# A change to a kernel

A Trainium2 kernel in Tile for eight cores. Each change is traced through the code before it is run; then its result is given, and at the end why.

## The inputs

From the reference program:

~~~python
kernel_name = 'mk_decoder_preln_d1_seqx_r4_855813'
~~~

The reference program's inputs, by name, type and shape, before any split over the cores:

~~~text
x: bfloat16 [8, 112, 512]
ctx_512: bfloat16 [8, 375, 128]
L0_attn_Wq: bfloat16 [512, 512]
L0_attn_bq: bfloat16 [512]
L0_attn_Wk: bfloat16 [512, 512]
L0_attn_bk: bfloat16 [512]
L0_attn_Wv: bfloat16 [512, 512]
L0_attn_bv: bfloat16 [512]
L0_attn_Wo: bfloat16 [512, 512]
L0_attn_bo: bfloat16 [512]
L0_xattn_Wq: bfloat16 [512, 512]
L0_xattn_Wkv_expand: bfloat16 [1024, 128]
L0_xattn_Wout: bfloat16 [512, 512]
L0_ffn_w_gating: bfloat16 [2, 512, 2048]
L0_ffn_w_linear: bfloat16 [2048, 512]
~~~

## The kernel

This version passes the check below.

~~~python
import numpy as np
import ml_dtypes
from concourse import mybir
from concourse.libnrt import PhysicalAddress, get_dma_mask_from_physical, logical_to_physical_core_id
from concourse.kernels.custom_comms.operand import DstId, remote_transfer
A = mybir.AluOpType
F = mybir.ActivationFunctionType
BF = mybir.dt.bfloat16
F32 = mybir.dt.float32
F16 = mybir.dt.float16
I16 = mybir.dt.int16
ET = mybir.EngineType
T = 112
E = 512
SC = 1.0 / float(np.sqrt(32.0))
ALL = ("core_a", "core_b", "hbm")
def input_shard_spec():
    return {
        "x": (ALL, None, None),
        "ctx_512": (ALL, None, None),
        "L0_xattn_Wq": (("core_a", "core_b"), "hbm"),
        "L0_xattn_Wout": (("core_a", "core_b"), "hbm"),
        "L0_xattn_Wkv_expand": (ALL, None),
        "L0_ffn_w_gating": (None, None, ALL),
        "L0_ffn_w_linear": (ALL, None),
    }
def _consts():
    p = np.arange(128)
    bf = ml_dtypes.bfloat16
    eye = np.eye(128, dtype=np.float32)
    perm = np.zeros((128, 128), np.float16)
    perm[p, p ^ 1] = 1.0
    pos = np.arange(T, dtype=np.float32)[None, :]
    theta = np.power(np.float32(10000.0), -(((p % 32) // 2) * 2).astype(np.float32) / 32)[:, None]
    cos = np.cos(pos * theta).astype(np.float16)
    sin = (np.sin(pos * theta) * np.where(p % 2 == 0, 1.0, -1.0)[:, None]).astype(np.float16)
    q = p[:, None]
    k = np.arange(T)[None, :]
    m = np.where(k > q, -1e30, 0.0).astype(bf)
    mt = np.where(q > k, -1e30, 0.0).astype(bf)
    a = np.concatenate([eye.astype(np.float16).view(np.int16), eye.astype(bf).view(np.int16)], axis=1)
    b = np.concatenate([x.view(np.int16) for x in (perm, cos, sin)], axis=1)
    d = np.concatenate([x.view(np.int16) for x in ((-eye).astype(bf), m, mt)], axis=1)
    return [np.ascontiguousarray(t) for t in (a, b, d, eye)]
def kernel(tc, ins, outs):
    nc = tc.nc
    V, S, P, PE, SY = nc.vector, nc.scalar, nc.gpsimd, nc.tensor, nc.sync
    out = outs[0]
    tabs = _consts()
    ca_d, cb_d, cd_d, ce_d = [nc.inline_tensor(t, name=f"ctab_{i}") for i, t in enumerate(tabs)]
    with tc.sbuf_pool(name="sb", bufs=1) as sb, tc.psum_pool(name="ps", bufs=1) as psp:
        def bank(i, shape, dt=F32):
            return psp.tile(shape, dt, tag=f"b{i}", name=f"b{i}", bufs=1)
        xin = sb.tile([T, E], BF, name="xin")
        ca = sb.tile([128, tabs[0].shape[1]], I16, name="ca")
        cbt = sb.tile([128, tabs[1].shape[1]], I16, name="cbt")
        cdt = sb.tile([128, tabs[2].shape[1]], I16, name="cdt")
        i32 = sb.tile([128, 128], F32, name="i32")
        wq = sb.tile([128, 4, E], BF, name="wq")
        wk = sb.tile([128, 4, E], BF, name="wk")
        wv = [sb.tile([128, 2, E], BF, name=f"wv{i}") for i in range(2)]
        wo = sb.tile([128, 4, E], BF, name="wo")
        brow = sb.tile([128, E], BF, name="brow")
        sel = sb.tile([128, 4, T], F16, name="sel")
        ctx = sb.tile([T, 128], BF, name="ctx")
        xw_in = sb.tile([128, 5, 128], BF, name="xw_in")
        xw_raw = sb.tile([128, 5, 128], BF, name="xw_raw")
        g_raw = sb.tile([128, 2, 4, 256], BF, name="g_raw")
        l_raw = sb.tile([128, 2, E], BF, name="l_raw")
        g_q = [sb.tile([128, 2, 4, 128], BF, name=f"g_q{h}") for h in range(2)]
        l_q = [sb.tile([128, E], BF, name=f"l_q{h}") for h in range(2)]
        xw = sb.tile([128, 8, 5, 128], BF, name="xw")
        gw = [sb.tile([128, 8, 2, 4, 128], BF, name=f"gw{h}") for h in range(2)]
        lw = [sb.tile([128, 8, E], BF, name=f"lw{h}") for h in range(2)]
        fin = [sb.tile([T, 8, 256], BF, name=f"fin{i}") for i in range(2)]
        fo = [sb.tile([T, 256], BF, name=f"fo{i}") for i in range(2)]
        wz = sb.tile([128, E], F16, name="wz")
        mhalf = sb.tile([128, 1], F32, name="mhalf")
        scr = sb.tile([1, 1], F32, name="scr")
        v1 = sb.tile([T, 16, 33], F16, name="v1")
        v2 = sb.tile([T, 16, 33], F16, name="v2")
        ident, identb = ca[:, 0:128].bitcast(F16), ca[:, 128:256].bitcast(BF)
        perm = cbt[:, 0:128].bitcast(F16)
        cos, sin = cbt[:, 128:240].bitcast(F16), cbt[:, 240:352].bitcast(F16)
        negi = cdt[:, 0:128].bitcast(BF)
        mask, maskt = cdt[:, 128:240].bitcast(BF), cdt[:, 240:352].bitcast(BF)
        hs = [slice(0, 256), slice(256, 512)]
        def warm(b, n, cols=E):
            t = bank(b, [128, E])
            for _ in range(n):
                PE.matmul(t[:, 0:cols], lhsT=wz[:, 0:128], rhs=wz[:, 0:cols], start=True, stop=True)
        def ln_stats(srcs):
            n = len(srcs)
            st = sb.tile([T, n, V.BN_STATS_DIM], F32, name="st", bufs=3)
            mv = sb.tile([T, 2], F32, name="mv", bufs=3)
            ve = sb.tile([T, 1], F32, name="ve", bufs=3)
            rstd = sb.tile([T, 1], F32, name="rstd", bufs=3)
            for i, x in enumerate(srcs):
                V.bn_stats(out=st[:, i], in_=x)
            V.bn_aggr(out=mv[:], in_=st[:])
            V.tensor_scalar(out=ve[:], in0=mv[:, 1:2], scalar1=1e-5, scalar2=None, op0=A.add)
            P.tensor_tensor(out=rstd[:], in0=ve[:], in1=mhalf[0:T], op=A.pow)
            return mv[:, 0:1], rstd[:, 0:1]
        def center(xr, mean, name):
            xc = [sb.tile([T, 256], F16, name=f"{name}{i}") for i in range(2)]
            V.tensor_scalar(out=xc[0][:], in0=xr[0][:], scalar1=mean, scalar2=None, op0=A.subtract)
            S.activation(out=xc[1][:], in_=xr[1][:], func=F.Identity, bias=mean, scale=-1.0)
            return xc
        def transpose_signed(xc, dst, b0, b1):
            for i, b in enumerate((b0, b1)):
                tp = bank(b, [128, 2, T])
                for c in range(2):
                    PE.matmul(tp[:, c, :], lhsT=xc[i][:, c * 128:(c + 1) * 128], rhs=(identb, negi)[i][0:T, 0:T], start=True, stop=True)
                (V.tensor_copy if i == 0 else S.copy)(out=dst[:, 2 * i:2 * i + 2, :], in_=tp[:])
        def row_bcast(rstd, b):
            rb = bank(b, [128, T])
            PE.matmul(rb[:], lhsT=rstd.to_broadcast([T, 128]), rhs=i32[0:T, 0:T], start=True, stop=True)
            rbs = sb.tile([128, T], F32, name="rbs")
            S.copy(out=rbs[:], in_=rb[:])
            return rbs
        def transpose4(src, dst, b0, b1):
            for i, b in enumerate((b0, b1)):
                tp = bank(b, [128, 2, T], F16)
                for c in range(2):
                    cc_ = 2 * i + c
                    PE.transpose(tp[:, c, :], src[:, cc_ * 128:(cc_ + 1) * 128], ident[0:T, 0:T])
                (V.tensor_copy if i == 0 else S.copy)(out=dst[:, 2 * i:2 * i + 2, :], in_=tp[:])
        def qa(src, t1):
            V.tensor_scalar(out=t1.bitcast(I16), in0=src.bitcast(I16), scalar1=0x7F80, scalar2=0x0040, op0=A.bitwise_and, op1=A.bitwise_or)
            V.tensor_scalar(out=t1, in0=t1, scalar1=1.5 * 2 ** -6, scalar2=16.0, op0=A.max, op1=A.mult)
        def open_bank(b, m):
            t = bank(b, [T, 4, T])
            PE.matmul(t[:], lhsT=identb[0:T, 0:T], rhs=m[0:T].unsqueeze(1).to_broadcast([T, 4, T]), start=True, stop=False)
            return t
        def attend(sg, qt, kt, vt, pfx, tb, pb, ob, split, hooks):
            for c in range(4):
                for j in range(4):
                    PE.matmul(sg[j][:, c, :], lhsT=qt[32 * j:32 * j + 32, c, :], rhs=kt[32 * j:32 * j + 32, c, :], start=False, stop=(c == 3))
            nm = sb.tile([T, 16], BF, name="nm" + pfx)
            pt = sb.tile([T, 4, 4, T], F16, name="pt" + pfx)
            o = sb.tile([T, 4, 4, 32], F16, name="o" + pfx)
            tg = [None] * 4
            po = [None] * 2
            def open_t(js):
                for j in js:
                    tg[j] = open_bank(tb[j], maskt)
                for c in range(4):
                    for j in js:
                        PE.matmul(tg[j][:, c, :], lhsT=kt[32 * j:32 * j + 32, c, :], rhs=qt[32 * j:32 * j + 32, c, :], start=False, stop=False)
            def close_t(j):
                for c in range(4):
                    i = 4 * j + c
                    PE.matmul(tg[j][:, c, :], lhsT=nm[:, i:i + 1].to_broadcast([T, T]), rhs=negi[0:T, 0:T], start=False, stop=(c == 3))
                S.activation(out=pt[:, j], in_=tg[j][:], func=F.Exp, scale=SC)
            def pv(j):
                for c in range(4):
                    PE.matmul(po[j // 2][:, j % 2, c, :], lhsT=pt[:, j, c, :], rhs=vt[:, 4 * c + j, :], start=True, stop=True)
            def norm(half):
                rec = sb.tile([T, 2, 4], F32, name="rec" + pfx, bufs=2)
                V.reciprocal(out=rec[:], in_=po[half][:, :, :, 32])
                V.tensor_tensor(out=o[:, :, 2 * half:2 * half + 2, :].rearrange("p c j d -> p j c d"), in0=po[half][:, :, :, 0:32], in1=rec[:].unsqueeze(3).to_broadcast([T, 2, 4, 32]), op=A.mult)
            open_t(range(split))
            for j in range(4):
                V.tensor_reduce(out=nm[:, 4 * j:4 * j + 4], in_=sg[j][:], axis=mybir.AxisListType.X, op=A.max)
            hooks[0]()
            close_t(0)
            close_t(1)
            open_t(range(split, 4))
            close_t(2)
            close_t(3)
            for half in range(2):
                po[half] = bank(pb[half], [T, 2, 4, 33])
                pv(2 * half)
                pv(2 * half + 1)
                hooks[1 + half]()
                norm(half)
            hooks[3]()
            ot = sb.tile([128, 4, T], F16, name="ot" + pfx)
            transpose4(o[:].rearrange("p a b c -> p (a b c)"), ot, ob[0], ob[1])
            hooks[4]()
            return ot
        def w4(k):
            return ins[k][:, :].rearrange("(c p) e -> p c e", p=128)
        V.memset(brow[:], 0.0)
        V.memset(wz[:], 0.0)
        V.memset(mhalf[:], -0.5)
        P.memset(sel[:], 0.0)
        for i in range(4):
            P.memset(sel[32 * i:32 * i + 1, i, :], 1.0)
        V.memset(v1[:, :, 32:33], 1.0)
        V.memset(v2[:, :, 32:33], 1.0)
        P.memset(fin[0][:], 0.0)
        V.memset(fin[1][:], 0.0)
        def bias_load(i):
            S.dma_start(out=brow[32 * i:32 * i + 1, :], in_=ins["L0_attn_" + ("bq", "bk", "bv", "bo")[i]][None, :])
        S.dma_start(out=wq[:], in_=w4("L0_attn_Wq"))
        bias_load(0)
        bias_load(1)
        S.activation(out=scr[:], in_=mhalf[0:1], func=F.Exp)
        bias_load(2)
        bias_load(3)
        SY.dma_start(out=xin[:], in_=ins["x"][0])
        SY.dma_start(out=ca[:], in_=ca_d[:, :])
        SY.dma_start(out=wk[:], in_=w4("L0_attn_Wk"))
        SY.dma_start(out=cbt[:], in_=cb_d[:, :])
        SY.dma_start(out=xw_raw[:, 0:2, :], in_=ins["L0_xattn_Wq"][:, :].rearrange("o (c i) -> o c i", c=2))
        SY.dma_start(out=xw_raw[:, 2:4, :], in_=ins["L0_xattn_Wout"][:, :].rearrange("o (c i) -> o c i", c=2))
        SY.dma_start(out=xw_raw[:, 4, :], in_=ins["L0_xattn_Wkv_expand"][:, :])
        SY.dma_start(out=wv[0][:], in_=w4("L0_attn_Wv")[:, 0:2])
        SY.dma_start(out=cdt[:], in_=cd_d[:, :])
        SY.dma_start(out=wv[1][:], in_=w4("L0_attn_Wv")[:, 2:4])
        G = ins["L0_ffn_w_gating"]
        for i in range(2):
            SY.dma_start(out=g_raw[:, i], in_=G[i].rearrange("(c p) h -> p c h", p=128))
        SY.dma_start(out=l_raw[:], in_=ins["L0_ffn_w_linear"][:, :].rearrange("(h p) e -> p h e", p=128))
        SY.dma_start(out=ctx[:], in_=ins["ctx_512"][0, 0:T, :])
        SY.dma_start(out=wo[:], in_=w4("L0_attn_Wo"))
        SY.dma_start(out=i32[:], in_=ce_d[:, :])
        with tc.collective(replica_groups=[list(range(8))], shared_outs=[xw[:], gw[0][:], gw[1][:], lw[0][:], lw[1][:], fin[0][:], fin[1][:]], sems=7) as cc, \
                tc.manual_schedule(engines={ET.PE, ET.DVE, ET.Activation, ET.Pool}):
            rs = cc.sems
            t1s = {}
            def piece(k):
                if k[0] == "g":
                    _, h, i = k
                    return g_raw[:, i, :, h * 128:(h + 1) * 128], g_q[h][:, i]
                h = k[1]
                return l_raw[:, h].rearrange("p (a b) -> p a b", a=4), l_q[h][:].rearrange("p (a b) -> p a b", a=4)
            def wqa(*k):
                t1s[k] = sb.tile([128, 4, 128], BF, name="wq1", bufs=4)
                qa(piece(k)[0], t1s[k][:])
            def wqb(eng, *k):
                t2 = sb.tile([128, 4, 128], BF, name="wq2", bufs=4)
                src, dst = piece(k)
                eng.tensor_tensor(out=t2[:], in0=t1s[k][:], in1=src, op=A.add)
                eng.tensor_tensor(out=dst, in0=t2[:], in1=t1s[k][:], op=A.subtract)
            def send_g(h):
                cc.remote_dma_broadcast_einops(gw[h][:], g_q[h][:], remote_sem=rs[1 + h], repeat="R p a b c -> S p R a b c")
            def send_l(h):
                cc.remote_dma_broadcast_einops(lw[h][:], l_q[h][:], remote_sem=rs[3 + h], repeat="R p a -> S p R a")
            warm(5, 8)
            mean, rstd = ln_stats([xin[:]])
            xn = sb.tile([T, E], F16, name="xn1")
            V.tensor_scalar(out=xn[:], in0=xin[:], scalar1=mean, scalar2=rstd, op0=A.subtract, op1=A.mult)
            xt = sb.tile([128, 4, T], F16, name="xt1")
            transpose4(xn, xt, 0, 1)
            pqk = []
            for w, bi in ((wq, 0), (wk, 1)):
                pq = bank(2 + bi, [128, 4, T])
                for m in range(4):
                    PE.matmul(pq[:, m, :], lhsT=brow[:, m * 128:(m + 1) * 128], rhs=sel[:, bi, :], start=True, stop=False)
                    for c in range(4):
                        PE.matmul(pq[:, m, :], lhsT=w[:, c, m * 128:(m + 1) * 128], rhs=xt[:, c, :], start=False, stop=(c == 3))
                pqk.append(pq)
            cosb, sinb = [t.unsqueeze(1).to_broadcast([128, 4, T]) for t in (cos, sin)]
            m1 = [sb.tile([128, 4, T], F16, name=f"m1{i}") for i in range(2)]
            m2 = [sb.tile([128, 4, T], F16, name=f"m2{i}") for i in range(2)]
            qr = [sb.tile([128, 4, T], F16, name=f"qr{i}") for i in range(2)]
            ks = sb.tile([128, 4, T], F16, name="ks")
            V.tensor_tensor(out=m2[0][:], in0=pqk[0][:], in1=sinb, op=A.mult)
            V.tensor_tensor(out=m1[0][:], in0=pqk[0][:], in1=cosb, op=A.mult)
            S.copy(out=ks[:], in_=pqk[1][:])
            V.tensor_tensor(out=m2[1][:], in0=ks[:], in1=sinb, op=A.mult)
            V.tensor_tensor(out=m1[1][:], in0=ks[:], in1=cosb, op=A.mult)
            tw = bank(4, [128, 5, 128], BF)
            for i in range(5):
                PE.transpose(tw[:, i, :], xw_raw[:, i, :], identb)
            prq = bank("B", [128, 4, T])
            PE.matmul(prq[:], lhsT=perm, rhs=m2[0][:], start=True, stop=False)
            PE.matmul(prq[:], lhsT=ident, rhs=m1[0][:], start=False, stop=True)
            S.copy(out=qr[0][:], in_=prq[:])
            S.copy(out=xw_in[:], in_=tw[:])
            pvv = bank("A", [T, E])
            def vmm(lhsT, rhs, start, stop):
                PE.matmul(pvv[:], lhsT=lhsT, rhs=rhs, start=start, stop=stop)
            vmm(sel[:, 2, :], brow[:], True, False)
            for c in range(2):
                vmm(xt[:, c, :], wv[0][:, c, :], False, False)
            prk = [bank(5, [128, 2, T]), bank(0, [128, 2, T])]
            for op, mm, st in ((perm, m2[1], True), (ident, m1[1], False)):
                for i in range(2):
                    PE.matmul(prk[i][:], lhsT=op, rhs=mm[:, 2 * i:2 * i + 2], start=st, stop=not st)
            V.tensor_copy(out=qr[1][:, 0:2], in_=prk[0][:])
            S.copy(out=qr[1][:, 2:4], in_=prk[1][:])
            sg = [open_bank(b, mask) for b in (1, 2, 3, "B")]
            for c in range(2):
                vmm(xt[:, 2 + c, :], wv[1][:, c, :], False, c == 1)
            S.copy(out=v1[:, :, 0:32], in_=pvv[:].rearrange("p (a b) -> p a b", a=16))
            cc.remote_dma_broadcast_einops(xw[:], xw_in[:], remote_sem=rs[0], repeat="R p a b -> S p R a b")
            xr = []
            def h1():
                wqa("g", 0, 0)
                wqb(P, "g", 0, 0)
            def h3():
                wqa("g", 0, 1)
                xr.extend([bank("A", [T, 256]), bank("B", [T, 256])])
                for i in range(2):
                    PE.matmul(xr[i][:], lhsT=identb[0:T, 0:T], rhs=xin[:, hs[i]], start=True, stop=False, skip_group_check=True)
                    PE.matmul(xr[i][:], lhsT=sel[:, 3, :], rhs=brow[:, hs[i]], start=False, stop=False, skip_group_check=True)
                warm(0, 2)
            def h4():
                wqb(V, "g", 0, 1)
                send_g(0)
            no = lambda: None
            ot = attend(sg, qr[0], qr[1], v1, "a", (4, 5, 0, 1), (2, 3), (4, 5), 3, (no, h1, no, h3, h4))
            for i in range(2):
                for c in range(4):
                    PE.matmul(xr[i][:], lhsT=ot[:, c, :], rhs=wo[:, c, hs[i]], start=False, stop=(c == 3), skip_group_check=True)
            mean, rstd = ln_stats([xr[0][:], xr[1][:]])
            tcx = bank(0, [128, T], BF)
            PE.transpose(tcx[:], ctx[:], identb[0:T, 0:T])
            ctxt = sb.tile([128, T], BF, name="ctxt")
            S.copy(out=ctxt[:], in_=tcx[:])
            sg = [open_bank(b, mask) for b in (1, 2)]
            warm(3, 3)
            xc = center(xr, mean, "xc2")
            xt2 = sb.tile([128, 4, T], F16, name="xt2")
            transpose_signed(xc, xt2, 3, 4)
            rbs = row_bcast(rstd, 5)
            wqa("g", 1, 0)
            wqb(P, "g", 1, 0)
            wqa("g", 1, 1)
            wqb(P, "g", 1, 1)
            cc.wait_inc(rs[0], 16, acquire=[xw[:]])
            pk = bank(0, [128, 4, T])
            for m in range(4):
                PE.matmul(pk[:, m, :], lhsT=xw[:, m, 4, :], rhs=ctxt[:], start=True, stop=True)
            k2 = sb.tile([128, 4, T], F16, name="k2")
            S.copy(out=k2[:], in_=pk[:])
            q2 = sb.tile([128, 4, T], F16, name="q2")
            for i in range(2):
                pq = bank(3 + i, [128, 2, T])
                for mm in range(2):
                    m = 2 * i + mm
                    for c in range(4):
                        PE.matmul(pq[:, mm, :], lhsT=xw[:, 2 * m + c // 2, c % 2, :], rhs=xt2[:, c, :], start=(c == 0), stop=(c == 3))
                V.tensor_tensor(out=q2[:, 2 * i:2 * i + 2], in0=pq[:], in1=rbs[:].unsqueeze(1).to_broadcast([128, 2, T]), op=A.mult)
            pv2 = bank(5, [T, 4, 128])
            PE.matmul(pv2[:], lhsT=ctxt[:], rhs=xw[:, 4:8, 4, :], start=True, stop=True)
            S.copy(out=v2[:, :, 0:32], in_=pv2[:].rearrange("p a (b c) -> p (a b) c", b=4))
            sg += [open_bank(b, mask) for b in (0, 5)]
            def g1():
                wqa("l", 0)
                wqb(P, "l", 0)
                send_g(1)
                send_l(0)
            def g3():
                wqa("l", 1)
                warm(1, 2)
            def g4():
                wqb(V, "l", 1)
                send_l(1)
            ot2 = attend(sg, q2, k2, v2, "b", (3, 4, 1, 2), (0, 5), (3, 4), 2, (no, g1, no, g3, g4))
            S.activation(out=scr[:], in_=mhalf[0:1], func=F.Gelu_apprx_tanh)
            xwo = xw[:].rearrange("p (m two) a b -> p m two a b", two=2)
            for i in range(2):
                for c in range(4):
                    PE.matmul(xr[i][:].rearrange("p (a b) -> p a b", a=2), lhsT=ot2[:, c, :], rhs=xwo[:, 2 * i:2 * i + 2, c // 2, 2 + c % 2, :], start=False, stop=(c == 3), skip_group_check=True)
            mean, rstd = ln_stats([xr[0][:], xr[1][:]])
            warm(2, 7)
            xc = center(xr, mean, "xc3")
            u1 = [sb.tile([T, 256], F16, name=f"u1{i}") for i in range(2)]
            u2 = [sb.tile([T, 256], F16, name=f"u2{i}") for i in range(2)]
            xq = [sb.tile([T, 256], F16, name=f"xq{i}") for i in range(2)]
            for i in range(2):
                V.tensor_scalar(out=xc[i][:], in0=xc[i][:], scalar1=rstd, scalar2=None, op0=A.mult)
            for i in range(2):
                V.tensor_scalar(out=u1[i][:].bitcast(I16), in0=xc[i][:].bitcast(I16), scalar1=0x7C00, scalar2=None, op0=A.bitwise_and)
            for i in range(2):
                V.tensor_scalar(out=u1[i][:], in0=u1[i][:], scalar1=2.0 ** -6, scalar2=1.5 * 2 ** 7, op0=A.max, op1=A.mult)
            for i in range(2):
                V.tensor_tensor(out=u2[i][:], in0=u1[i][:], in1=xc[i][:], op=A.add)
            for i in range(2):
                V.tensor_tensor(out=xq[i][:], in0=u2[i][:], in1=u1[i][:], op=A.subtract)
            warm(3, 4)
            xt3 = sb.tile([128, 4, T], F16, name="xt3")
            transpose_signed(xq, xt3, 0, 1)
            for h in range(2):
                cc.wait_inc(rs[1 + h], 16, acquire=[gw[h][:]])
            for h in range(2):
                cc.wait_inc(rs[3 + h], 16, acquire=[lw[h][:]])
            grp = [(0, 0, 4), (0, 4, 4), (1, 0, 4), (1, 4, 2), (1, 6, 2)]
            gb = [(2, 3), (4, 5), (0, 1), (2, 3), (4, 5)]
            aqs = []
            def lin(n, i):
                h, a0, na = grp[n]
                for a in range(na):
                    PE.matmul(xr[i][:], lhsT=aqs[n][:, a, :], rhs=lw[h][:, a0 + a, hs[i]], start=False, stop=(n == 4 and a == na - 1), skip_group_check=True)
            for n, (h, a0, na) in enumerate(grp):
                pg, pf = [bank(b, [128, na, T]) for b in gb[n]]
                for i, pp in ((0, pg), (1, pf)):
                    for a in range(na):
                        for c in range(4):
                            PE.matmul(pp[:, a, :], lhsT=gw[h][:, a0 + a, i, c, :], rhs=xt3[:, c, :], start=(c == 0), stop=(c == 3))
                gl, ac, t1, t2 = [sb.tile([128, na, T], BF, name=f"{nm}{na}", bufs=2) for nm in ("gl", "ac", "fa", "fb")]
                aq = sb.tile([128, na, T], BF, name=f"aq{n}")
                S.activation(out=gl[:], in_=pg[:], func=F.Gelu_apprx_tanh)
                if n < 3:
                    fb = sb.tile([128, na, T], BF, name="ff", bufs=2)
                    S.copy(out=fb[:], in_=pf[:])
                    V.tensor_tensor(out=ac[:], in0=fb[:], in1=gl[:], op=A.mult)
                else:
                    V.tensor_tensor(out=ac[:], in0=pf[:], in1=gl[:], op=A.mult)
                qa(ac[:], t1[:])
                V.tensor_tensor(out=t2[:], in0=t1[:], in1=ac[:], op=A.add)
                (P if n < 2 else V).tensor_tensor(out=aq[:], in0=t2[:], in1=t1[:], op=A.subtract)
                aqs.append(aq)
                if n == 3:
                    lin(0, 0)
                    lin(0, 1)
            lin(1, 0)
            lin(1, 1)
            for n in (2, 3, 4):
                lin(n, 0)
            V.tensor_copy(out=fo[0][:], in_=xr[0][:])
            for n in (2, 3, 4):
                lin(n, 1)
            S.copy(out=fo[1][:], in_=xr[1][:])
            for arm in tc.SwitchCoreId([ET.Pool], n=256):
                rank = arm.logical % 8
                me = arm.pa.phys
                node = [logical_to_physical_core_id(lg, arm.node_id_4, trn_type="TRN2") for lg in range(128)]
                first = arm.logical % 128 - rank
                dst = node[first]
                pa = PhysicalAddress.from_phys(dst)
                total = sum(bin(get_dma_mask_from_physical(node[first + r], dst)).count("1") for r in range(8))
                for i in range(2):
                    cc.remote_dma_fused([remote_transfer(
                        dst_ids=[DstId(rid=pa.rid, pnc=pa.pnc)], dma_engine_mask=get_dma_mask_from_physical(me, dst),
                        remote_sem=rs[5 + i].sem, src=fo[i][:], dst=fin[i][:, rank, :])])
                if rank == 0:
                    for i in range(2):
                        cc.wait_inc(rs[5 + i], total, acquire=[fin[i][:]])
        for i in range(2):
            (SY, S)[i].dma_start(out=out[:, :, hs[i]].rearrange("b t e -> t b e"), in_=fin[i][:])
~~~

## The check

Each version is built for the chip and then run in the instruction-level simulator with its race detector on. The run must end, and the outputs must be finite and agree with the reference within bounds. A version can fail by a data race, a semaphore race, a deadlock, NaN or inf, wrong values, a read of memory that it has not written, or a refusal by the build. The simulator fills memory that was never written with NaN and refuses most reads of bytes that still belong to an earlier tile. Tile gives a tile its slot at its first write; tiles of one tag take their slots in the order in which the code first writes them, while other ready work may be reordered; a deadlock over slots is found when the kernel is built.

## Change 1, to the kernel above

~~~diff
--- before.py
+++ after.py
@@ -60,8 +60,8 @@
         wk = sb.tile([128, 4, E], BF, name="wk")
         wv = [sb.tile([128, 2, E], BF, name=f"wv{i}") for i in range(2)]
         wo = sb.tile([128, 4, E], BF, name="wo")
-        brow = sb.tile([128, E], BF, name="brow")
-        sel = sb.tile([128, 4, T], F16, name="sel")
+        brow = [sb.tile([128, E], BF, name=f"brow{i}") for i in range(2)]
+        sel = sb.tile([128, 2, T], F16, name="sel")
         ctx = sb.tile([T, 128], BF, name="ctx")
         xw_in = sb.tile([128, 5, 128], BF, name="xw_in")
         xw_raw = sb.tile([128, 5, 128], BF, name="xw_raw")
@@ -132,21 +132,26 @@
             t = bank(b, [T, 4, T])
             PE.matmul(t[:], lhsT=identb[0:T, 0:T], rhs=m[0:T].unsqueeze(1).to_broadcast([T, 4, T]), start=True, stop=False)
             return t
-        def attend(sg, qt, kt, vt, pfx, tb, pb, ob, split, hooks):
-            for c in range(4):
-                for j in range(4):
-                    PE.matmul(sg[j][:, c, :], lhsT=qt[32 * j:32 * j + 32, c, :], rhs=kt[32 * j:32 * j + 32, c, :], start=False, stop=(c == 3))
+        def attend(sg, qt, kt, vt, pfx, tb, pb, ob, hooks):
             nm = sb.tile([T, 16], BF, name="nm" + pfx)
             pt = sb.tile([T, 4, 4, T], F16, name="pt" + pfx)
             o = sb.tile([T, 4, 4, 32], F16, name="o" + pfx)
             tg = [None] * 4
             po = [None] * 2
+            def mm_s(js):
+                for c in range(4):
+                    for j in js:
+                        PE.matmul(sg[j][:, c, :], lhsT=qt[32 * j:32 * j + 32, c, :], rhs=kt[32 * j:32 * j + 32, c, :], start=False, stop=(c == 3))
+            def mm_t(js):
+                for c in range(4):
+                    for j in js:
+                        PE.matmul(tg[j][:, c, :], lhsT=kt[32 * j:32 * j + 32, c, :], rhs=qt[32 * j:32 * j + 32, c, :], start=False, stop=False)
             def open_t(js):
                 for j in js:
                     tg[j] = open_bank(tb[j], maskt)
-                for c in range(4):
-                    for j in js:
-                        PE.matmul(tg[j][:, c, :], lhsT=kt[32 * j:32 * j + 32, c, :], rhs=qt[32 * j:32 * j + 32, c, :], start=False, stop=False)
+            def maxes(js):
+                for j in js:
+                    V.tensor_reduce(out=nm[:, 4 * j:4 * j + 4], in_=sg[j][:], axis=mybir.AxisListType.X, op=A.max)
             def close_t(j):
                 for c in range(4):
                     i = 4 * j + c
@@ -159,15 +164,7 @@
                 rec = sb.tile([T, 2, 4], F32, name="rec" + pfx, bufs=2)
                 V.reciprocal(out=rec[:], in_=po[half][:, :, :, 32])
                 V.tensor_tensor(out=o[:, :, 2 * half:2 * half + 2, :].rearrange("p c j d -> p j c d"), in0=po[half][:, :, :, 0:32], in1=rec[:].unsqueeze(3).to_broadcast([T, 2, 4, 32]), op=A.mult)
-            open_t(range(split))
-            for j in range(4):
-                V.tensor_reduce(out=nm[:, 4 * j:4 * j + 4], in_=sg[j][:], axis=mybir.AxisListType.X, op=A.max)
-            hooks[0]()
-            close_t(0)
-            close_t(1)
-            open_t(range(split, 4))
-            close_t(2)
-            close_t(3)
+            hooks[0](mm_s, mm_t, open_t, close_t, maxes)
             for half in range(2):
                 po[half] = bank(pb[half], [T, 2, 4, 33])
                 pv(2 * half)
@@ -181,26 +178,25 @@
             return ot
         def w4(k):
             return ins[k][:, :].rearrange("(c p) e -> p c e", p=128)
-        V.memset(brow[:], 0.0)
         V.memset(wz[:], 0.0)
+        V.memset(brow[0][:], 0.0)
         V.memset(mhalf[:], -0.5)
+        V.memset(brow[1][:], 0.0)
         P.memset(sel[:], 0.0)
-        for i in range(4):
+        for i in range(2):
             P.memset(sel[32 * i:32 * i + 1, i, :], 1.0)
         V.memset(v1[:, :, 32:33], 1.0)
         V.memset(v2[:, :, 32:33], 1.0)
         P.memset(fin[0][:], 0.0)
         V.memset(fin[1][:], 0.0)
-        def bias_load(i):
-            S.dma_start(out=brow[32 * i:32 * i + 1, :], in_=ins["L0_attn_" + ("bq", "bk", "bv", "bo")[i]][None, :])
-        S.dma_start(out=wq[:], in_=w4("L0_attn_Wq"))
-        bias_load(0)
-        bias_load(1)
+        def bias_load(eng, i):
+            eng.dma_start(out=brow[i // 2][32 * (i % 2):32 * (i % 2) + 1, :], in_=ins["L0_attn_" + ("bq", "bk", "bv", "bo")[i]][None, :])
+        SY.dma_start(out=xin[:], in_=ins["x"][0])
+        SY.dma_start(out=wq[:], in_=w4("L0_attn_Wq"))
+        bias_load(S, 0)
+        SY.dma_start(out=ca[:], in_=ca_d[:, :])
+        bias_load(S, 1)
         S.activation(out=scr[:], in_=mhalf[0:1], func=F.Exp)
-        bias_load(2)
-        bias_load(3)
-        SY.dma_start(out=xin[:], in_=ins["x"][0])
-        SY.dma_start(out=ca[:], in_=ca_d[:, :])
         SY.dma_start(out=wk[:], in_=w4("L0_attn_Wk"))
         SY.dma_start(out=cbt[:], in_=cb_d[:, :])
         SY.dma_start(out=xw_raw[:, 0:2, :], in_=ins["L0_xattn_Wq"][:, :].rearrange("o (c i) -> o c i", c=2))
@@ -208,14 +204,14 @@
         SY.dma_start(out=xw_raw[:, 4, :], in_=ins["L0_xattn_Wkv_expand"][:, :])
         SY.dma_start(out=wv[0][:], in_=w4("L0_attn_Wv")[:, 0:2])
         SY.dma_start(out=cdt[:], in_=cd_d[:, :])
+        bias_load(SY, 2)
+        bias_load(SY, 3)
         SY.dma_start(out=wv[1][:], in_=w4("L0_attn_Wv")[:, 2:4])
         G = ins["L0_ffn_w_gating"]
         for i in range(2):
             SY.dma_start(out=g_raw[:, i], in_=G[i].rearrange("(c p) h -> p c h", p=128))
-        SY.dma_start(out=l_raw[:], in_=ins["L0_ffn_w_linear"][:, :].rearrange("(h p) e -> p h e", p=128))
+        SY.dma_start(out=wo[:], in_=w4("L0_attn_Wo"))
         SY.dma_start(out=ctx[:], in_=ins["ctx_512"][0, 0:T, :])
-        SY.dma_start(out=wo[:], in_=w4("L0_attn_Wo"))
-        SY.dma_start(out=i32[:], in_=ce_d[:, :])
         with tc.collective(replica_groups=[list(range(8))], shared_outs=[xw[:], gw[0][:], gw[1][:], lw[0][:], lw[1][:], fin[0][:], fin[1][:]], sems=7) as cc, \
                 tc.manual_schedule(engines={ET.PE, ET.DVE, ET.Activation, ET.Pool}):
             rs = cc.sems
@@ -248,7 +244,7 @@
             for w, bi in ((wq, 0), (wk, 1)):
                 pq = bank(2 + bi, [128, 4, T])
                 for m in range(4):
-                    PE.matmul(pq[:, m, :], lhsT=brow[:, m * 128:(m + 1) * 128], rhs=sel[:, bi, :], start=True, stop=False)
+                    PE.matmul(pq[:, m, :], lhsT=brow[0][:, m * 128:(m + 1) * 128], rhs=sel[:, bi, :], start=True, stop=False)
                     for c in range(4):
                         PE.matmul(pq[:, m, :], lhsT=w[:, c, m * 128:(m + 1) * 128], rhs=xt[:, c, :], start=False, stop=(c == 3))
                 pqk.append(pq)
@@ -273,36 +269,52 @@
             pvv = bank("A", [T, E])
             def vmm(lhsT, rhs, start, stop):
                 PE.matmul(pvv[:], lhsT=lhsT, rhs=rhs, start=start, stop=stop)
-            vmm(sel[:, 2, :], brow[:], True, False)
             for c in range(2):
-                vmm(xt[:, c, :], wv[0][:, c, :], False, False)
-            prk = [bank(5, [128, 2, T]), bank(0, [128, 2, T])]
+                vmm(xt[:, c, :], wv[0][:, c, :], c == 0, False)
+            sg = [open_bank(b, mask) for b in (0, 1, 5)]
+            prk = [bank(2 + i, [128, 2, T]) for i in range(2)]
             for op, mm, st in ((perm, m2[1], True), (ident, m1[1], False)):
                 for i in range(2):
                     PE.matmul(prk[i][:], lhsT=op, rhs=mm[:, 2 * i:2 * i + 2], start=st, stop=not st)
             V.tensor_copy(out=qr[1][:, 0:2], in_=prk[0][:])
             S.copy(out=qr[1][:, 2:4], in_=prk[1][:])
-            sg = [open_bank(b, mask) for b in (1, 2, 3, "B")]
-            for c in range(2):
-                vmm(xt[:, 2 + c, :], wv[1][:, c, :], False, c == 1)
-            S.copy(out=v1[:, :, 0:32], in_=pvv[:].rearrange("p (a b) -> p a b", a=16))
+            sg.append(open_bank("B", mask))
+            S.dma_start(out=l_raw[:], in_=ins["L0_ffn_w_linear"][:, :].rearrange("(h p) e -> p h e", p=128))
+            S.dma_start(out=i32[:], in_=ce_d[:, :])
             cc.remote_dma_broadcast_einops(xw[:], xw_in[:], remote_sem=rs[0], repeat="R p a b -> S p R a b")
             xr = []
+            def h0(mm_s, mm_t, open_t, close_t, maxes):
+                open_t([0])
+                mm_s(range(4))
+                mm_t([0])
+                maxes(range(4))
+                for c in range(2):
+                    vmm(xt[:, 2 + c, :], wv[1][:, c, :], False, False)
+                vmm(sel[:, 0, :], brow[1][:], False, True)
+                S.copy(out=v1[:, :, 0:32], in_=pvv[:].rearrange("p (a b) -> p a b", a=16))
+                open_t([1, 2])
+                close_t(0)
+                mm_t([1, 2])
+                close_t(1)
+                open_t([3])
+                mm_t([3])
+                close_t(2)
+                close_t(3)
             def h1():
                 wqa("g", 0, 0)
                 wqb(P, "g", 0, 0)
-            def h3():
-                wqa("g", 0, 1)
                 xr.extend([bank("A", [T, 256]), bank("B", [T, 256])])
                 for i in range(2):
                     PE.matmul(xr[i][:], lhsT=identb[0:T, 0:T], rhs=xin[:, hs[i]], start=True, stop=False, skip_group_check=True)
-                    PE.matmul(xr[i][:], lhsT=sel[:, 3, :], rhs=brow[:, hs[i]], start=False, stop=False, skip_group_check=True)
+                    PE.matmul(xr[i][:], lhsT=sel[:, 1, :], rhs=brow[1][:, hs[i]], start=False, stop=False, skip_group_check=True)
+            def h3():
+                wqa("g", 0, 1)
                 warm(0, 2)
             def h4():
                 wqb(V, "g", 0, 1)
                 send_g(0)
             no = lambda: None
-            ot = attend(sg, qr[0], qr[1], v1, "a", (4, 5, 0, 1), (2, 3), (4, 5), 3, (no, h1, no, h3, h4))
+            ot = attend(sg, qr[0], qr[1], v1, "a", (4, 2, 3, 0), (1, 5), (2, 3), (h0, h1, no, h3, h4))
             for i in range(2):
                 for c in range(4):
                     PE.matmul(xr[i][:], lhsT=ot[:, c, :], rhs=wo[:, c, hs[i]], start=False, stop=(c == 3), skip_group_check=True)
@@ -312,21 +324,25 @@
             ctxt = sb.tile([128, T], BF, name="ctxt")
             S.copy(out=ctxt[:], in_=tcx[:])
             sg = [open_bank(b, mask) for b in (1, 2)]
-            warm(3, 3)
+            cc.wait_inc(rs[0], 16, acquire=[xw[:]])
+            pk = bank(0, [128, 4, T])
+            for m in range(4):
+                PE.matmul(pk[:, m, :], lhsT=xw[:, m, 4, :], rhs=ctxt[:], start=True, stop=True)
+            pv2 = bank(5, [T, 4, 128])
+            PE.matmul(pv2[:], lhsT=ctxt[:], rhs=xw[:, 4:8, 4, :], start=True, stop=True)
+            warm(3, 2)
             xc = center(xr, mean, "xc2")
+            k2 = sb.tile([128, 4, T], F16, name="k2")
+            S.copy(out=k2[:], in_=pk[:])
             xt2 = sb.tile([128, 4, T], F16, name="xt2")
             transpose_signed(xc, xt2, 3, 4)
-            rbs = row_bcast(rstd, 5)
+            rbs = row_bcast(rstd, 0)
+            S.copy(out=v2[:, :, 0:32], in_=pv2[:].rearrange("p a (b c) -> p (a b) c", b=4))
+            sg.append(open_bank(5, mask))
             wqa("g", 1, 0)
             wqb(P, "g", 1, 0)
             wqa("g", 1, 1)
             wqb(P, "g", 1, 1)
-            cc.wait_inc(rs[0], 16, acquire=[xw[:]])
-            pk = bank(0, [128, 4, T])
-            for m in range(4):
-                PE.matmul(pk[:, m, :], lhsT=xw[:, m, 4, :], rhs=ctxt[:], start=True, stop=True)
-            k2 = sb.tile([128, 4, T], F16, name="k2")
-            S.copy(out=k2[:], in_=pk[:])
             q2 = sb.tile([128, 4, T], F16, name="q2")
             for i in range(2):
                 pq = bank(3 + i, [128, 2, T])
@@ -335,10 +351,23 @@
                     for c in range(4):
                         PE.matmul(pq[:, mm, :], lhsT=xw[:, 2 * m + c // 2, c % 2, :], rhs=xt2[:, c, :], start=(c == 0), stop=(c == 3))
                 V.tensor_tensor(out=q2[:, 2 * i:2 * i + 2], in0=pq[:], in1=rbs[:].unsqueeze(1).to_broadcast([128, 2, T]), op=A.mult)
-            pv2 = bank(5, [T, 4, 128])
-            PE.matmul(pv2[:], lhsT=ctxt[:], rhs=xw[:, 4:8, 4, :], start=True, stop=True)
-            S.copy(out=v2[:, :, 0:32], in_=pv2[:].rearrange("p a (b c) -> p (a b) c", b=4))
-            sg += [open_bank(b, mask) for b in (0, 5)]
+            sg.append(open_bank(0, mask))
+            warm(3, 1)
+            def g0(mm_s, mm_t, open_t, close_t, maxes):
+                mm_s(range(4))
+                open_t([0])
+                mm_t([0])
+                maxes(range(4))
+                open_t([1])
+                close_t(0)
+                mm_t([1])
+                open_t([2])
+                close_t(1)
+                mm_t([2])
+                open_t([3])
+                mm_t([3])
+                close_t(2)
+                close_t(3)
             def g1():
                 wqa("l", 0)
                 wqb(P, "l", 0)
@@ -350,7 +379,7 @@
             def g4():
                 wqb(V, "l", 1)
                 send_l(1)
-            ot2 = attend(sg, q2, k2, v2, "b", (3, 4, 1, 2), (0, 5), (3, 4), 2, (no, g1, no, g3, g4))
+            ot2 = attend(sg, q2, k2, v2, "b", (3, 4, 1, 2), (0, 5), (3, 4), (g0, g1, no, g3, g4))
             S.activation(out=scr[:], in_=mhalf[0:1], func=F.Gelu_apprx_tanh)
             xwo = xw[:].rearrange("p (m two) a b -> p m two a b", two=2)
             for i in range(2):
@@ -362,8 +391,8 @@
             u1 = [sb.tile([T, 256], F16, name=f"u1{i}") for i in range(2)]
             u2 = [sb.tile([T, 256], F16, name=f"u2{i}") for i in range(2)]
             xq = [sb.tile([T, 256], F16, name=f"xq{i}") for i in range(2)]
-            for i in range(2):
-                V.tensor_scalar(out=xc[i][:], in0=xc[i][:], scalar1=rstd, scalar2=None, op0=A.mult)
+            V.tensor_scalar(out=xc[0][:], in0=xc[0][:], scalar1=rstd, scalar2=None, op0=A.mult)
+            S.activation(out=xc[1][:], in_=xc[1][:], func=F.Copy, scale=rstd)
             for i in range(2):
                 V.tensor_scalar(out=u1[i][:].bitcast(I16), in0=xc[i][:].bitcast(I16), scalar1=0x7C00, scalar2=None, op0=A.bitwise_and)
             for i in range(2):
@@ -386,7 +415,9 @@
                 h, a0, na = grp[n]
                 for a in range(na):
                     PE.matmul(xr[i][:], lhsT=aqs[n][:, a, :], rhs=lw[h][:, a0 + a, hs[i]], start=False, stop=(n == 4 and a == na - 1), skip_group_check=True)
-            for n, (h, a0, na) in enumerate(grp):
+            acts = []
+            def gate(n):
+                h, a0, na = grp[n]
                 pg, pf = [bank(b, [128, na, T]) for b in gb[n]]
                 for i, pp in ((0, pg), (1, pf)):
                     for a in range(na):
@@ -395,23 +426,49 @@
                 gl, ac, t1, t2 = [sb.tile([128, na, T], BF, name=f"{nm}{na}", bufs=2) for nm in ("gl", "ac", "fa", "fb")]
                 aq = sb.tile([128, na, T], BF, name=f"aq{n}")
                 S.activation(out=gl[:], in_=pg[:], func=F.Gelu_apprx_tanh)
+                ff = pf
                 if n < 3:
-                    fb = sb.tile([128, na, T], BF, name="ff", bufs=2)
-                    S.copy(out=fb[:], in_=pf[:])
-                    V.tensor_tensor(out=ac[:], in0=fb[:], in1=gl[:], op=A.mult)
-                else:
-                    V.tensor_tensor(out=ac[:], in0=pf[:], in1=gl[:], op=A.mult)
-                qa(ac[:], t1[:])
+                    ff = sb.tile([128, na, T], BF, name="ff", bufs=2)
+                    S.copy(out=ff[:], in_=pf[:])
+                acts.append((ff, gl, ac, t1, t2))
+                aqs.append(aq)
+            def act_mul(n):
+                ff, gl, ac, t1, t2 = acts[n]
+                V.tensor_tensor(out=ac[:], in0=ff[:], in1=gl[:], op=A.mult)
+            def act_and(n):
+                ff, gl, ac, t1, t2 = acts[n]
+                V.tensor_scalar(out=t1[:].bitcast(I16), in0=ac[:].bitcast(I16), scalar1=0x7F80, scalar2=0x0040, op0=A.bitwise_and, op1=A.bitwise_or)
+            def act_max(n):
+                t1 = acts[n][3]
+                V.tensor_scalar(out=t1[:], in0=t1[:], scalar1=1.5 * 2 ** -6, scalar2=16.0, op0=A.max, op1=A.mult)
+            def act_add(n):
+                ff, gl, ac, t1, t2 = acts[n]
                 V.tensor_tensor(out=t2[:], in0=t1[:], in1=ac[:], op=A.add)
-                (P if n < 2 else V).tensor_tensor(out=aq[:], in0=t2[:], in1=t1[:], op=A.subtract)
-                aqs.append(aq)
+            def act_sub(eng, n):
+                ff, gl, ac, t1, t2 = acts[n]
+                eng.tensor_tensor(out=aqs[n][:], in0=t2[:], in1=t1[:], op=A.subtract)
+            for n in range(5):
+                gate(n)
+                if n < 3:
+                    act_mul(n)
+                    act_and(n)
+                    act_max(n)
+                    act_add(n)
+                    act_sub(P, n)
                 if n == 3:
                     lin(0, 0)
-                    lin(0, 1)
-            lin(1, 0)
-            lin(1, 1)
-            for n in (2, 3, 4):
-                lin(n, 0)
+            act_mul(3)
+            act_and(3)
+            act_max(3)
+            act_mul(4)
+            act_add(3)
+            act_and(4)
+            act_sub(V, 3)
+            act_max(4)
+            act_add(4)
+            act_sub(V, 4)
+            for n, i in ((1, 0), (0, 1), (1, 1), (2, 0), (3, 0), (4, 0)):
+                lin(n, i)
             V.tensor_copy(out=fo[0][:], in_=xr[0][:])
             for n in (2, 3, 4):
                 lin(n, 1)
~~~

### Trace

1. The hunks in order.
 - `brow` becomes two tiles; `sel` shrinks to `[128, 2, T]`.
 - `attend` loses `split`. Its matmuls, maxes and opens become closures, ordered by `hooks[0]`.
 - The memsets are reordered. `wq` moves to the SY queue, biases 2 and 3 move to SY, and `wo` goes ahead of `ctx`.
 - The q/k bias matmuls read `brow[0]`.
 - The v bias matmul moves to the end of the `pvv` group. `sg` opens banks 0, 1, 5, B and `prk` takes banks 2, 3. `l_raw` and `i32` load on the S queue.
 - `h0` is new, and the `xr` opening moves from `h3` to `h1`. Attention "a" uses tb (4,2,3,0), pb (1,5), ob (2,3).
 - The `rs[0]` wait, `pk` and `pv2` move up. `row_bcast` takes bank 0, and `g0` is new.
 - One `xc` scaling goes to the Scalar engine as Copy.
 - The gate loop is split into stages, with `n=2`'s subtraction on Pool and the `lin` calls reordered.

2. Bias rows: does each selector meet its own bias? `brow[i // 2][32 * (i % 2)...]` puts bq in `brow[0]` row 0, bk in `brow[0]` row 32, bv in `brow[1]` row 0 and bo in `brow[1]` row 32. The memset `sel[32 * i:32 * i + 1, i, :]` for i = 0, 1 puts ones at row 0 of slice 0 and row 32 of slice 1. The q and k loop uses `sel[:, bi, :]` with `brow[0]`: rows 0 and 32. `vmm(sel[:, 0, :], brow[1][:], False, True)` picks bv, and `sel[:, 1, :]` with `brow[1]` picks bo. The other rows of both tiles are zeroed by `V.memset(brow[0][:], 0.0)` and `V.memset(brow[1][:], 0.0)` before the loads. All four match.

3. The `pvv` group in bank A. Its first matmul has start when `c == 0`; the second, the two from `h0` and the bias matmul have start False, and the last has stop. The Trainium skill's PSUM page says a start clears only its own bank on the quadrants written. In between, PE starts go to banks 0, 1, 5, 2, 3, B and 4, never A. The sum is therefore whole: four K-chunks and a bias. `S.copy` to `v1` follows, ahead of the first `pv`.

4. Slots before attention "a": does any first write wait for a reader issued later?
 - Bank 0: transpose output, copied by V before `sg[0]`.
 - Bank 1: transpose output, copied by S.
 - Bank 5: the warm tile only.
 - Banks 2, 3 for `prk`: `pqk[0]` is read by two V products and `pqk[1]` by `S.copy(out=ks...)`, all issued earlier.
 - Bank B for `sg[3]`: `prq` was copied to `qr[0]`.
Every earlier reader stands above the new write.

5. `h0`, slot by slot. `open_t([0])` takes bank 4, whose `tw` was copied to `xw_in`. `mm_s(range(4))` fills banks 0, 1, 5, B; `maxes` reads all four. `open_t([1, 2])` takes banks 2, 3 after both `qr[1]` copies. `close_t(0)` needs `nm` columns 0..3, from the first max. `open_t([3])` takes bank 0 after that same max. `mm_t([3])` precedes `close_t(3)`, so each `tg[j]` gets mask, four scores, four shifts, then exp. `po[0]` takes bank 1 and `po[1]` bank 5, both after their maxes. `h1` opens `xr` in A, after the `v1` copy, and in B, after the fourth max. `warm(0, 2)` follows the exp of `tg[3]`. The output transposes in banks 2, 3 follow the exps of `tg[1]`, `tg[2]`. No cycle here.

6. Could row-tiled score matmuls of different row groups collide in one bank? The inner loop runs j over 32-row slices, but bank `sg[j]` or `tg[j]` only ever receives row group j, besides the full-height opening and closing matmuls. Each row tile keeps its own PSUM tile, so that question closes.

7. Between the attentions.
 - `tcx` in bank 0 follows the warm tile and is read by `S.copy` to `ctxt`; `pk` in bank 0 then follows that copy.
 - `pv2` in bank 5 follows `norm(1)`.
 - `warm(3, 2)` follows the copy out of transpose bank 3.
 - `transpose_signed` takes 3 and 4; bank 4's last tile was `tg[0]`, read by its exp.
 - `row_bcast(rstd, 0)` follows `S.copy(out=k2...)`.
 - `sg.append(open_bank(5, mask))` follows the `v2` copy; `pq` takes 3, 4 after the V and S copies.
 - `sg.append(open_bank(0, mask))` follows the `rbs` copy.
The list order is banks 1, 2, 5, 0, indexed 0..3.

8. `g0` with tb (3,4,1,2). Bank 3 follows the one-matmul warm tile, bank 4 follows `pq`, read by V into `q2`. `open_t([2])` in bank 1 follows the max of `sg[0]`; `open_t([3])` in bank 2 follows the max of `sg[1]`. `po` takes bank 0 (`sg[3]`, reduced) and bank 5 (`sg[2]`, reduced). `ob` 3, 4 follow the exps of `tg[0]`, `tg[1]`. Order holds for all eight.

9. The earlier `cc.wait_inc(rs[0], 16, acquire=[xw[:]])`: can it block its own producer on some core? Each core issues `remote_dma_broadcast_einops(xw[:], ...)` before `attend` "a", well above the wait, and the Pool pow for `rstd` also stands above it. The wait now precedes the `g 1` quantisation, which no peer's `xw` send needs. All reads of `xw`, `pk` first, remain below it. The count 16 and its sends are unaltered.

10. The moved loads. `l_raw` is first read in `g1` and `i32` in `row_bcast`; both DMAs are issued on S earlier, and Tile attaches the waits. Neither load transposes or casts.

11. Scalar Copy with a per-partition scale: `S.activation(out=xc[1][:], in_=xc[1][:], func=F.Copy, scale=rstd)`. The Trainium skill's ScalarE page gives scale as an immediate or a `[128,1]` per-partition operand, and lists copy among functions present in every set. `rstd` is `[T, 1]` fp32 in SBUF, the data fp16 in SBUF. Bias stays at its default. The sign of `xc[1]` remains negated for `negi`. Values equal the Vector form up to rounding.

12. The gate stages. For na = 4 (n = 0, 1, 2) with two buffers, n = 2's `gl` and `ff` need `act_mul(0)`, `ac` needs `act_add(0)` and `t1`, `t2` need `act_sub(P, 0)`, all issued in trip 0. For na = 2 (n = 3, 4) two slots serve two tiles, so delaying their products is harmless. Banks: n = 3 reuses 2, 3 after n = 0's gelu and S copy; n = 4 reuses 4, 5 after n = 1's. The unread `pf` of n = 3 and n = 4 lie in 3 and 5, with no later tile. `act_sub(P, 2)` has SBUF operands only. In the tail each n goes mul, and, max, add, sub in order.

13. `lin` coverage: xr[0] gets 0, then 1, 2, 3, 4; xr[1] gets 0, 1, then 2, 3, 4. Each appears once, stop on the last. `aqs` holds five entries before n = 4 is used.

14. Forecast: no fault is expected. The riskiest new access is `open_t([3])` writing bank 0 while `sg[0]` was there; `maxes(range(4))`, issued before it, releases that tile. A smaller residue is whether the builder takes Copy with an operand scale, which the page supports.

Verdict before the run: it passes the check (chance of passing: 88 in 100).

### Result

The version passed the check.

## Why change 1 passed

A near version read memory that it had not written, or went out of bounds:

~~~text
concourse.bass_interp.WorkerFailure: Worker process crashed during simulation: 7 (exit code 1)
Worker 7 raised RuntimeError: Attempt to read data for sbuf tensor aq0_728 (id: 107) accessed memory that's uninitialized
~~~

From that version to this one:

~~~diff
--- before.py
+++ after.py
@@ -450,12 +450,12 @@
             for n in range(5):
                 gate(n)
+                if n < 3:
+                    act_mul(n)
+                    act_and(n)
+                    act_max(n)
+                    act_add(n)
+                    act_sub(P, n)
                 if n == 3:
                     lin(0, 0)
-            for n in range(3):
-                act_mul(n)
-                act_and(n)
-                act_max(n)
-                act_add(n)
-                act_sub(P, n)
             act_mul(3)
             act_and(3)
~~~

The place where the near version broke is the early `lin(0, 0)` under `if n == 3:`. It reads `aqs[0]`, and `gate(0)` only creates that tile and lists it with `aqs.append(aq)`. The sole writer of the bytes is `act_sub`, through `out=aqs[n][:]`. Splitting the old gate loop into closures separated creating the tile from writing it.

This version keeps `act_sub(P, 0)` inside trip 0, under `if n < 3:`, three trips before the read. The tensor engine's read therefore has an earlier write to depend on.

The near version ran the five stages for groups 0 to 2 in a `for n in range(3):` loop after the gate loop. There `lin(0, 0)` stood above every write of `aq0`, and the simulator stopped on "sbuf tensor aq0_728 (id: 107) accessed memory that's uninitialized". The tensor named is exactly the one that `lin(0, 0)` reads.

The rule comes from the message and from Tile's dependency tracking by access history: a read that the code writes before the first write has no write to wait for. What a chip would compute from those bytes was not run.

The trace in hindsight. The forecast was right. Step 12 holds the deciding fact, that `act_sub(P, 0)` is among the stages "all issued in trip 0", but it uses it only for reuse of the two-buffer slots. Step 13 counts the `lin` calls and notes that `aqs` "holds five entries before n = 4 is used"; it does not set the write of `aq0` against the read at `n == 3`. Step 14 names bank 0 as the riskiest access, while the near run failed on `aq0`. Step 9's worry about blocking is moot: `cc.wait_inc` in its default form holds no engine, and later accesses to `xw` on this core wait for the 16. The pass settles the doubt over Copy with an operand scale for the build and the simulator.

To carry over. When a loop body is split into stages and a list of tiles is filled at creation, check that each early consumer stands after the stage that writes its tile, since a filled list entry is not a written tile.
